# A change to a kernel

A Trainium2 kernel in raw Bass. Each change is traced through the code before it is run; then its result is given, and at the end why.

## The inputs

The reference program's inputs, by name, type and shape:

~~~text
x: float32 [16, 64, 256]
ctx_768: float32 [16, 1024, 192]
L0_xattn_Wq: float32 [256, 256]
L0_xattn_bq: float32 [256]
L0_xattn_Wk: float32 [256, 192]
L0_xattn_bk: float32 [256]
L0_xattn_Wv: float32 [256, 192]
L0_xattn_bv: float32 [256]
L0_attn_w_qkv: float32 [256, 768]
L0_attn_ln_w: float32 [256]
L0_attn_w_proj: float32 [256, 256]
L0_ffn_gate_w: float32 [8, 256]
L0_ffn_w1: float32 [8, 256, 704]
L0_ffn_w2: float32 [8, 704, 256]
L0_ffn_w3: float32 [8, 256, 704]
L0_ffn_sw1: float32 [256, 384]
L0_ffn_sw2: float32 [384, 256]
L0_ffn_sw3: float32 [256, 384]
L1_xattn_Wq: float32 [256, 256]
L1_xattn_bq: float32 [256]
L1_xattn_Wkv: float32 [512, 192]
L1_xattn_bkv: float32 [512]
L1_xattn_Wo: float32 [256, 256]
L1_xattn_bo: float32 [256]
L1_attn_attention_mask: int32 [4, 512]
L1_attn_ln_attn_g: float32 [256]
L1_attn_ln_attn_b: float32 [256]
L1_attn_Wq: float32 [256, 256]
L1_attn_bq: float32 [256]
L1_attn_Wk: float32 [256, 256]
L1_attn_bk: float32 [256]
L1_attn_Wv: float32 [256, 256]
L1_attn_bv: float32 [256]
L1_attn_ln_conv_g: float32 [256]
L1_attn_ln_conv_b: float32 [256]
L1_attn_conv_w: float32 [256, 64, 4]
L1_attn_conv_b: float32 [256]
L1_attn_ln_boom_g: float32 [256]
L1_attn_ln_boom_b: float32 [256]
L1_attn_Wb: float32 [1024, 256]
L1_attn_bb: float32 [1024]
L1_attn_Wu: float32 [256, 1024]
L1_attn_bu: float32 [256]
L1_ffn_router_W: float32 [256, 8]
L1_ffn_router_b: float32 [8]
L1_ffn_W1: float32 [8, 256, 1024]
L1_ffn_b1: float32 [8, 1024]
L1_ffn_W2: float32 [8, 1024, 256]
L1_ffn_b2: float32 [8, 256]
L2_xattn_Wq: float32 [256, 512]
L2_xattn_Wk: float32 [192, 512]
L2_xattn_Wv: float32 [192, 512]
L2_xattn_Wo: float32 [512, 256]
L2_xattn_bo: float32 [256]
L2_attn_theta_log: float32 [128]
L2_attn_nu_log: float32 [128]
L2_attn_gamma_log: float32 [128]
L2_attn_B_re: float32 [128, 256]
L2_attn_B_im: float32 [128, 256]
L2_attn_C_re: float32 [256, 128]
L2_attn_C_im: float32 [256, 128]
L2_attn_D: float32 [256]
L2_ffn_Wg: float32 [256, 8]
L2_ffn_bg: float32 [8]
L2_ffn_W1: float32 [8, 256, 1024]
L2_ffn_W2: float32 [8, 256, 1024]
L2_ffn_W3: float32 [8, 1024, 256]
L3_xattn_Wq: float32 [256, 512]
L3_xattn_Wk: float32 [192, 512]
L3_xattn_Wv: float32 [192, 512]
L3_xattn_Wo: float32 [512, 256]
L3_xattn_bo: float32 [256]
L3_attn_in_proj_w: float32 [256, 1024]
L3_attn_conv_w: float32 [512, 1, 3]
L3_attn_conv_b: float32 [512]
L3_attn_x_proj_w: float32 [512, 544]
L3_attn_dt_proj_w: float32 [512, 512]
L3_attn_dt_proj_b: float32 [512]
L3_attn_out_proj_w: float32 [512, 256]
L3_attn_A_log: float32 [512, 16]
L3_attn_D_param: float32 [512]
L3_ffn_k0: bool [512, 1024]
L3_ffn_k1: bool [1024, 1024]
L3_ffn_k2: bool [1024, 256]
L3_ffn_s0: float32 []
L3_ffn_s1: float32 []
L3_ffn_s2: float32 []
~~~

## The kernel

This version passes the check below. Parts that the changes do not touch are left out, as marked.

~~~python
import concourse.bass as bass
from concourse import mybir
from contextlib import ExitStack
F32 = mybir.dt.float32
F32R = mybir.dt.float32r
U8 = mybir.dt.uint8
I32 = mybir.dt.int32
ALU = mybir.AluOpType
ACT = mybir.ActivationFunctionType
AX = mybir.AxisListType
P = 128
B, S, D = 16, 64, 256
T = B * S
NT = T // P
DC = D // P
SK, CC = 1024, 192
C1 = CC - P
KT = SK // P
HALF = 512
HT = NT // 2
EPS = 1e-5
LANDINGS = ((0, 1), (2, 3), (4, 5), (6,), (7,))
LANDING = [n for n, tiles in enumerate(LANDINGS) for _ in tiles]
class Chip:
    SEMS = 36
    def __init__(self, nc):
        self.nc = nc
        self.sets = [[nc.alloc_semaphore(f"stage_{s}_{n}") for n in range(self.SEMS)] for s in range(2)]
        self.stages = self.names = self.normed_tiles = 0
        self.late = None
        self.folded = nc.alloc_semaphore("residual_folded")
        self.rows_cleared = nc.alloc_semaphore("rows_cleared")
        self.scattered = nc.alloc_semaphore("rows_scattered")
        self.gathered = [nc.alloc_semaphore(f"rows_gathered_{n}") for n in range(len(LANDINGS))]
        self.gathered_early = [nc.alloc_semaphore(f"early_rows_gathered_{n}") for n in range(2)]
        self.moved = self.routed = 0
        self.up_bias_in = [nc.alloc_semaphore(f"up_bias_in_{n}") for n in range(2)]
        self.slots_cleared = nc.alloc_semaphore("slots_cleared")
        self.slots_scattered = nc.alloc_semaphore("slots_scattered")
        self.slots_gathered = [nc.alloc_semaphore(f"slots_gathered_{n}") for n in range(len(LANDINGS))]
        self.slots_gathered_early = [nc.alloc_semaphore(f"early_slots_gathered_{n}") for n in range(2)]
        self.far = nc.alloc_semaphore("weights_of_later_stages")
        self.far_loads = 0
        self.keys_in = [nc.alloc_semaphore(f"keys_in_{n}") for n in range(4)]
        self.context_in = [nc.alloc_semaphore(f"context_in_{n}") for n in range(4)]
        self.lam_ready, self.angle_ready = nc.alloc_semaphore("lambda_ready"), nc.alloc_semaphore("angle_ready")
        self.phase_steps = nc.alloc_semaphore("phase_steps")
        self.first_keys_in, self.first_context_in = nc.alloc_semaphore("first_keys_in"), nc.alloc_semaphore("first_context_in")
        self.first_keys = self.first_contexts = 0
        self.step_filled, self.step_copied = nc.alloc_semaphore("step_weights_filled"), nc.alloc_semaphore("step_weights_copied")
        self.step_kept = nc.alloc_semaphore("step_weights_kept")
        self.first_up_in = [nc.alloc_semaphore(f"first_experts_up_{n}") for n in range(2)]
        self.first_down_in = [nc.alloc_semaphore(f"first_experts_down_{n}") for n in range(2)]
    def load_far(self, sync, loads):
        for to, source in loads:
# ... lines 56 to 60 left out
class Stage:
    def __init__(self, chip):
        self.chip, self.nc = chip, chip.nc
        self.mine = list(chip.sets[chip.stages % 2])
        self.other = chip.sets[(chip.stages + 1) % 2]
# ... lines 66 to 73 left out
    def sbuf(self, *shape, dtype=F32):
        self.chip.names = n = self.chip.names + 1
        return self.stack.enter_context(self.nc.sbuf_tensor(f"buf{n}", list(shape), dtype))
    def psum(self, *shape):
        self.chip.names = n = self.chip.names + 1
        return self.stack.enter_context(self.nc.psum_tensor(f"acc{n}", list(shape), F32))
# ... lines 80 to 91 left out
    def __init__(self, eng, sem, base=0):
        self.eng, self.sem, self.base, self.n = eng, sem, base, 0
# ... lines 94 to 97 left out
class Statistics:
    def __init__(self, chip, st, src, twice=False, ahead=False):
        self.src, self.twice, self.n, self.ahead = src, twice, chip.norm, ahead
        self.measured, self.rooted = st.sems(2)
        self.raw = st.sbuf(P, NT, 6)
    def tile(self, dve, j):
        n = self.n
        if self.ahead and j == NT - 1:
            return
        dve.bn_stats(self.raw[:, j, :], self.src[:, j, :]).then_inc(self.measured, 1)
        dve.wait_ge(self.measured, 2 * j + 1)
        dve.bn_aggr(n.mv[:, j, :], self.raw[:, j, :]).then_inc(self.measured, 1)
    def close(self, dve):
# ... lines 111 to 115 left out
        if self.twice:
# ... lines 117 to 120 left out
        if self.twice:
# ... lines 122 to 126 left out
    def root(self, act):
# ... lines 128 to 134 left out
        if self.twice:
            act.wait_ge(self.measured, 2 * NT + 3)
            act.activation(n.std[:, :], n.var[:, :], ACT.Sqrt, bias=n.eps[:, 0:1]).then_inc(self.rooted, 1)
class Ahead:
    def __init__(self, chip, st, statistics, keep, tiles):
        self.chip, self.statistics, self.keep, self.tiles = chip, statistics, keep, tiles
        self.links = 0
        self.rooted, self.inverted, self.normed, self.turned = st.sems(4)
        chip.normed_tiles = tiles
# ... lines 144 to 175 left out
    def copy(self, act, acc, dst, gain=None):
        act.wait_ge(self.turned, 1)
        for c in range(DC):
            if gain is None:
                act.copy(dst[:, c, halves(0)], acc(c))
            else:
                act.activation(dst[:, c, halves(0)], acc(c), ACT.Identity, bias=gain[:, 1, c:c + 1], scale=gain[:, 0, c:c + 1])
class FirstHalf:
    def __init__(self, chip, st, statistics, keep, dst, banks):
        self.chip, self.statistics, self.keep, self.dst, self.banks = chip, statistics, keep, dst, banks
        self.scaled, self.by_act, self.by_dve, self.turned = st.sems(4)
        chip.normed_tiles = HT
# ... lines 188 to 194 left out
    def on_vector(self, dve, measure):
# ... lines 196 to 204 left out
        dve.tensor_copy(self.dst[:, 1, halves(0)], self.banks[1])
    def on_scalar(self, act):
# ... lines 207 to 222 left out
        act.copy(self.dst[:, 0, halves(0)], self.banks[0])
    def on_tensor(self, pe):
        for j, sem, value in ((0, self.by_act, 1), (1, self.by_act, 2), (2, self.by_dve, 1), (3, self.by_act, 3)):
            pe.wait_ge(sem, value)
            for c in range(DC):
                ins = pe.transpose(self.banks[c][:, tile(j)], self.keep[:, j, tile(c)], self.chip.ident[:, :])
# ... lines 229 to 231 left out
        self.chip, self.landed = chip, landed
    def one_tile(self, dve, c, X, j):
        chip, n = self.chip, self.chip.norm
# ... lines 235 to 262 left out
class StepWeights:
# ... lines 264 to 268 left out
    def products(self, pe, banks, units):
        C = 4
        for n in units:
            a, r = n // C, n % C
            ins = pe.matmul(banks[a][:, :], self.x_part[:, r, tile(a)], self.dt[:, r, :], start=(r == 0), stop=(r == C - 1))
            if r == C - 1:
                ins.then_inc(self.filled, 1)
    def keep(self, act, banks, out, dram, a):
        act.wait_ge(self.filled, a + 1)
        act.copy(out[:, a, :], banks[a][:, :]).then_inc(self.copied, 1)
# ... lines 279 to 304 left out
def normed_jobs(chip, src, keep, dst, ident, jobs, loads=(), gain=None, twice=False, sets=(), setup=None, early=None,
                at=None, then=None, nbanks=4, also=None, stats=None, own=None, each_half=None, rest_at=None, ahead=None, both=False):
    nc = chip.nc
    n = chip.norm
    first, chip.normed_tiles = chip.normed_tiles, 0
    late, chip.late = chip.late, None
    rstd, shift = (n.rstd2, n.shift2) if twice else (n.rstd, n.shift)
# ... lines 312 to 316 left out
    with Stage(chip) as st:
        turned = [[None if late and h == 0 else st.psum(P, HALF) for h in range(2)] for c in range(DC)]
        banks = [st.psum(P, HALF) for _ in range(nbanks)]
        (cleared, dve_normed, act_normed, features_turned, dve_copied, act_copied, prepared, filled, act_done, dve_done,
         steps, act_steps, last_measured, last_rooted) = st.sems(14)
        done = {"act": act_done, "dve": dve_done, "steps": steps, "act_steps": act_steps}
        early, then, at = early or {}, then or {}, at or {}
        statistics = Statistics(chip, st, stats, ahead=ahead is not None) if stats is not None else None
        next_norm = Ahead(chip, st, statistics, ahead, NT - 1) if ahead is not None else None
        features = Features(first, both, dve_copied, act_copied)
# ... lines 327 to 335 left out
        def turn_rest(pe):
            if first:
                turn_tiles(pe, range(HT, NT))
                if sets:
                    pe.wait_ge(cleared, len(sets))
        features.turn_rest = turn_rest
        work = own(st, turned, banks, features, act_steps, statistics, next_norm) if own is not None else {}
        turn, counts = [], {"act": 0, "dve": 0}
        for _, _, _, on, _ in jobs:
            counts[on] += 1
            turn.append(counts[on])
        if rest_at is None:
            rest_at = next((i for i, job in enumerate(jobs) if job[0]), len(jobs))
# ... lines 349 to 354 left out
        def copy_by_act(act, c, h):
            if gain is None:
                return act.copy(to(c, h), source(c, h))
            return act.activation(to(c, h), source(c, h), ACT.Identity, bias=gain[:, 1, c:c + 1], scale=gain[:, 0, c:c + 1])
# ... lines 359 to 372 left out
        def _(dve):
# ... lines 374 to 387 left out
            for buffer, value in sets:
# ... lines 389 to 394 left out
            for h in range(0 if first else 2):
                dve.wait_ge(features_turned, 4 * h + 4)
                if gain is None:
                    dve.tensor_copy(to(1, h), source(1, h)).then_inc(dve_copied, 1)
                else:
                    dve.tensor_scalar(to(1, h), source(1, h), gain[:, 0, 1:2], gain[:, 1, 1:2], ALU.mult, ALU.add
# ... lines 401 to 405 left out
            for i, (half, pairs, (r, w), on, write) in enumerate(jobs):
                if i in at.get("dve", {}):
                    at["dve"][i](dve, done)
                if on == "dve":
                    dve.wait_ge(filled, i + 1)
                    write(dve, banks[i % nbanks][rows(r), 0:w]).then_inc(dve_done, 1)
# ... lines 412 to 418 left out
        def _(act):
# ... lines 420 to 441 left out
            for i, (half, pairs, (r, w), on, write) in enumerate(jobs):
                if first and not late and i == rest_at:
# ... lines 444 to 446 left out
                if on == "act":
                    act.wait_ge(filled, i + 1)
                    write(act, banks[i % nbanks][rows(r), 0:w]).then_inc(act_done, 1)
            if "act" in then:
                then["act"](act, done)
            if next_norm:
                next_norm.wait_normed(act)
# ... lines 454 to 456 left out
        def _(pe):
            if not first:
                idle_products(chip, pe, banks[nbanks - 1], 1)
                turn_tiles(pe, range(NT))
                if sets:
                    pe.wait_ge(cleared, len(sets))
# ... lines 463 to 465 left out
            for i, (half, pairs, (r, w), on, write) in enumerate(jobs):
                if i == rest_at:
                    turn_rest(pe)
                if half + 1 > halves_in:
                    halves_in = half + 1
                    features.wait(pe, half)
# ... lines 472 to 474 left out
                for k, (lhsT, rhs) in enumerate(pairs):
                    ins = pe.matmul(banks[i % nbanks][rows(r), 0:w], lhsT, rhs, start=(k == 0),
# ... lines 477 to 482 left out
        if "pool" in work or next_norm:
            @block.gpsimd
            def _(pool):
                if "pool" in work:
                    work["pool"](pool)
                if next_norm:
                    next_norm.scale(pool)
def matmul_jobs(chip, jobs, loads, setup=None, nbanks=6, then=None, stats=None, twice=False, ahead=(), also=None, first=None,
                between=None):
    nc = chip.nc
    with Stage(chip) as st:
        banks = [st.psum(P, HALF) for _ in range(nbanks)]
        loaded, prepared, filled, act_done, dve_done, steps, act_steps, pool_steps = st.sems(8)
        done = {"act": act_done, "dve": dve_done, "steps": steps, "act_steps": act_steps, "pool_steps": pool_steps}
        then = then or {}
        turn, counts = [], {"act": 0, "dve": 0}
        for _, _, on, _ in jobs:
            counts[on] += 1
            turn.append(counts[on])
        statistics = Statistics(chip, st, stats, twice=twice) if stats is not None else None
# ... lines 503 to 514 left out
        def _(pe):
# ... lines 516 to 519 left out
            for n, (pairs, (r, w), on, write) in enumerate(jobs):
# ... lines 521 to 523 left out
                for k, (lhsT, rhs) in enumerate(pairs):
                    ins = pe.matmul(banks[n % nbanks][rows(r), 0:w], lhsT, rhs, start=(k == 0),
# ... lines 526 to 530 left out
        def _(act):
# ... lines 532 to 537 left out
            for n, (pairs, (r, w), on, write) in enumerate(jobs):
                if on == "act":
                    act.wait_ge(filled, n + 1)
                    write(act, banks[n % nbanks][rows(r), 0:w]).then_inc(act_done, 1)
# ... lines 542 to 546 left out
        def _(dve):
# ... lines 548 to 554 left out
            for n, (pairs, (r, w), on, write) in enumerate(jobs):
                if on == "dve":
                    dve.wait_ge(filled, n + 1)
                    write(dve, banks[n % nbanks][rows(r), 0:w]).then_inc(dve_done, 1)
# ... lines 559 to 573 left out
def copy_out(dst):
    def write(eng, acc):
        return eng.copy(dst, acc) if is_scalar_engine(eng) else eng.tensor_copy(dst, acc)
    return write
# ... lines 578 to 584 left out
class Phases:
    def __init__(self, chip, sb, w):
        self.chip = chip
# ... lines 588 to 591 left out
        self.loads = [(self.par[:, n:n + 1], w["L2_attn_" + x]) for n, x in enumerate(("theta_log", "nu_log", "gamma_log"))
                      ] + [(self.restart[:, :], w["L2_attn_restart"].partition_broadcast(P))]
# ... lines 594 to 596 left out
        chip, par = self.chip, self.par
# ... lines 598 to 642 left out
def lru(chip, X, xn, xnT, ident, w, front, ahead):
# ... lines 644 to 646 left out
    with ExitStack() as es:
        sb = buffers(chip, es)
# ... lines 649 to 655 left out
        def decays(act, done):
            act.activation(by_batch(decay[:, :]), ph.restart[:, :].unsqueeze(1).broadcast_to([P, B, S]), ACT.Copy,
                           scale=ph.size).then_inc(done["act_steps"], 1)
        def recurrence(st, turned, banks, features, act_steps, statistics, next_norm):
            driven, steps, turned_back, read_out, added = st.sems(5)
            out = [turned[n % 2][n // 2] for n in range(4)]
            def on_pe(pe):
                for h in range(2):
                    features.wait(pe, h)
                    for n, wt in enumerate((Bre, Bim)):
                        for k in range(DC):
                            ins = pe.matmul(banks[2 * h + n][:, :], wt[:, k, :], xnT[:, k, halves(h)], start=(k == 0),
                                            stop=(k == DC - 1))
                        ins.then_inc(driven, 1)
                        if h == 0 and n == 0:
                            features.turn_rest(pe)
# ... lines 672 to 684 left out
            def on_dve(dve):
                c = Chain(dve, steps)
                half = [P, B // 2, S]
                def table(t):
                    return t[:, 0:S].unsqueeze(1).broadcast_to(half)
                def times(to, value, t):
                    return dve.tensor_tensor(by_batch(to), by_batch(value), table(t), ALU.mult)
                for h in range(2):
                    re, im = banks[2 * h][:, :], banks[2 * h + 1][:, :]
# ... lines 694 to 701 left out
                    dve.wait_ge(act_steps, 1)
# ... lines 703 to 721 left out
            return {"pe": on_pe, "dve": on_dve, "sync": on_sync, "idle": banks[3]}
        normed_jobs(chip, X, xn, xnT, ident, [],
                    loads=[(Cre[:, :], w["C_re"]), (Cim[:, :], w["C_im"]), (Dd[:, :, :], w["D"])],
                    then={"act": decays}, stats=X, own=recurrence)
def front_views(chip, *shapes):
    views, at = [], 0
    for shape in shapes:
# ... lines 729 to 736 left out
        views.append(v)
        at += n
    return views
def buffers(chip, es):
    def sb(*shape, dtype=F32):
        chip.names = n = chip.names + 1
        return es.enter_context(chip.nc.sbuf_tensor(f"buf{n}", list(shape), dtype))
    return sb
def tile(j):
    return slice(j * P, (j + 1) * P)
# ... lines 747 to 749 left out
def binary_mlp(chip, X, xn, xnT, ident, w, front, ahead):
    F = 1024
    FC = F // P
    CHUNKS = 2 * FC
    with ExitStack() as es:
        sb = buffers(chip, es)
        W0, W1, W2 = chip.signs, sb(P, FC, F, dtype=F32R), sb(P, FC, D, dtype=F32R)
        upper, lower = [sb(P, FC, HALF, dtype=F32R) for _ in range(3)], [sb(P, FC, HALF, dtype=F32R) for _ in range(3)]
# ... lines 758 to 762 left out
        def home(c):
            return (0, 1, 2, 0)[c // FC], c % FC
        def mlp(st, turned, banks, features, act_steps, statistics, next_norm):
            (scaled, x_split, filled, evicted, rounded, split_by_dve, split_by_pool, bits_by_act, bits_by_dve,
             finished, stored) = st.sems(11)
            ring = banks + [turned[c][h] for c in range(DC) for h in range(2)]
# ... lines 769 to 776 left out
            def on_pe(pe):
                for g in range(4):
                    h = g // 2
                    if g % 2 == 0:
                        features.wait(pe, h)
                    if g == 1:
                        pe.wait_ge(x_split, 2 * DC)
                    for n, x in enumerate((x_upper, x_lower)):
                        if n and g % 2 == 0:
                            pe.wait_ge(x_split, DC * h + DC)
                        for c in range(4 * g, 4 * g + 4):
                            if n == 0 and c >= 8:
                                pe.wait_ge(evicted, c - 7)
                            for k in range(DC):
                                ins = pe.matmul(chunk_bank(c)[:, :], W0[:, k, tile(c % FC)], x[:, k, halves(h)],
# ... lines 792 to 794 left out
                for c in range(CHUNKS, 2 * CHUNKS):
                    h = c // FC - 2
                    pe.wait_ge(evicted, c - 7)
                    for k in range(FC):
                        if c == CHUNKS:
                            pe.wait_ge((bits_by_act, bits_by_dve)[k % 2], k // 2 + 1)
                        if c % FC == 0:
                            wait_split(pe, h * FC + k)
                        for n, x in enumerate((upper[h], lower[h])):
                            ins = pe.matmul(chunk_bank(c)[:, :], W1[:, k, tile(c % FC)], x[:, k, :],
                                            start=(k == 0 and n == 0), stop=(k == FC - 1 and n == 1))
                    ins.then_inc(filled, 1)
                pe.wait_ge(bits_by_act, FC // 2 + 2)
                for j in range(NT):
                    h = j // 4
                    pe.wait_ge(evicted, 2 * CHUNKS - 7 + j)
                    for k in range(FC):
                        c = CHUNKS + h * FC + k
                        if j % 4 == 0:
                            wait_split(pe, c)
                        for n, x in enumerate((upper[home(c)[0]], lower[home(c)[0]])):
                            ins = pe.matmul(chunk_bank(j)[:, 0:D], x[:, k, tile(j % 4)], W2[:, k, :],
                                            start=(k == 0 and n == 0), stop=(k == FC - 1 and n == 1))
                    ins.then_inc(filled, 1)
            def on_dve(dve):
# ... lines 820 to 823 left out
                for c in range(2 * CHUNKS):
# ... lines 825 to 831 left out
                    if c % 2 and c < FC:
# ... lines 833 to 837 left out
            def on_act(act, done):
                act.wait_ge(scaled, 2)
                for c in range(2 * CHUNKS):
# ... lines 841 to 846 left out
                    if c % 2 and c < FC:
# ... lines 848 to 869 left out
        def split_features(dve, h, turned, dve_copied, act_copied):
            dve.wait_ge(dve_copied, h + 1)
            for c in (1, 0):
                if c == 0:
                    dve.wait_ge(act_copied, h + 1)
                dve.tensor_tensor(x_lower[:, c, halves(h)], turned[c][h][:, :], x_upper[:, c, halves(h)].bitcast(F32), ALU.subtract
                                  ).then_inc(work["x_split"], 1)
        normed_jobs(chip, X, xn, x_upper, ident, [],
                    loads=[(sc[:, n:n + 1], w[f"s{n}"].partition_broadcast(P)) for n in range(3)],
                    each_half=split_features, own=mlp, then={"act": lambda act, done: work["act"](act, done)})
def conv_pool_mlp_front(chip, w):
    cw, cb, gains = front_views(chip, (DC, 4, P), (D,), (3, 2, DC))
    return (cw, cb, gains), [(cw[:, :, :, :], w["conv_w"]), (cb, w["conv_b"].partition_broadcast(P))] + [
        (gains[:, i, n, :], w[f"ln_{x}_{y}"]) for i, x in enumerate(("conv", "attn", "boom")) for n, y in enumerate("gb")]
def conv_pool_mlp(chip, X, xn, xnT, ident, w, front, ahead):
    K, F = 4, 1024
    FC = F // P
    PAD = K - 1
    cw, cb, gains = front
    with ExitStack() as es:
# ... lines 890 to 898 stand in the diff
            hp = ib(P, DC, B, S + PAD)
            def first_norm(act, done):
                n = chip.norm
                for j in range(NT):
                    act.activation(xn[:, j, :], X[:, j, :], ACT.Identity, bias=n.shift[:, j:j + 1],
                                   scale=n.rstd[:, j:j + 1]).then_inc(done["act_steps"], 1)
            def convolved(st, turned, banks, features, act_steps, statistics, next_norm):
                biased, filled, summed = st.sems(3)
                def on_pe(pe):
                    for j in range(NT):
                        if j % 4 == 0:
                            features.wait(pe, j // 4)
                        if j >= 4:
                            pe.wait_ge(summed, j - 3)
                        for c in range(DC):
                            for k in range(K):
                                for x in range(2):
                                    ins = pe.matmul(banks[j % 4][x * S:x * S + S, c * P:c * P + P],
                                                    hp[:, c, 2 * j + x, k:k + S], cw[:, c, k, :], start=(k == 0),
                                                    stop=(k == K - 1))
                        ins.then_inc(filled, 1)
                def on_dve(dve):
                    for j in range(NT):
                        dve.wait_ge(act_steps, j + 1)
                        dve.tensor_tensor(xn[:, j, :], xn[:, j, :], cb, ALU.add).then_inc(biased, 1)
                        dve.wait_ge(biased, j + 1)
                        dve.wait_ge(filled, j + 1)
                        dve.tensor_tensor(H[:, j, :], xn[:, j, :], banks[j % 4][:, 0:D], ALU.add).then_inc(summed, 1)
                        dve.wait_ge(summed, j + 1)
                        statistics.tile(dve, j)
                    chip.wait_far(dve)
                return {"pe": on_pe, "dve": on_dve, "idle": turned[1][1]}
# ... lines 931 to 938 stand in the diff
            v_sb, t_sb = [st.sbuf(P, D) for _ in range(3)], [st.sbuf(P, D) for _ in range(2)]
            acc_qk, acc_v = turned[0], turned[1]
            acc_pq, acc_pk = banks[0:2], banks[2:4]
            projected, evicted, queries_pooled, keyed, keys_pooled, valued, added = st.sems(7)
            def on_pe(pe):
                def project(j):
                    x = j % 2
                    if j < 2:
                        features.wait(pe, j)
                    else:
                        pe.wait_ge(evicted, 2 * j - 2)
                    for c in range(DC):
                        pe.matmul(acc_qk[x][:, :], aT[:, c, tile(j)], W[:, 0:2, c, :], start=(c == 0), stop=(c == DC - 1))
                    if j == 0:
                        features.turn_rest(pe)
                    for c in range(DC):
                        ins = pe.matmul(acc_v[x][:, 0:D], aT[:, c, tile(j)], W[:, 2, c, :], start=(c == 0),
                                        stop=(c == DC - 1))
                    ins.then_inc(projected, 1)
                def pool_queries(j):
# ... lines 959 to 969 left out
                for i in range(NT + 2):
                    if i < NT:
                        project(i)
                    if i == NT:
                        pe.wait_ge(evicted, 2 * NT - 2)
                        next_norm.turn(pe, lambda c, j: turned[c][0][:, tile(j)])
# ... lines 976 to 979 left out
            def on_dve(dve):
                def keep(j):
# ... lines 982 to 985 left out
                    dve.tensor_tensor(qk_sb[j % 2][:, :], acc_qk[j % 2][:, :], bqkv[:, 0:2 * D], ALU.add
# ... lines 987 to 989 left out
                    dve.tensor_tensor(v_sb[j % 3][:, :], acc_v[j % 2][:, 0:D], bqkv[:, 2 * D:3 * D], ALU.add
# ... lines 991 to 998 left out
                def by_values(j):
                    dve.wait_ge(keys_pooled, j + 1)
                    if j:
                        next_norm.invert(dve, j - 1)
# ... lines 1003 to 1007 left out
                    dve.tensor_tensor(H[:, j, :], H[:, j, :], t_sb[j % 2][:, :], ALU.add).then_inc(added, 1)
                    dve.wait_ge(added, j + 1)
                    statistics.tile(dve, j)
                for i in range(NT + 2):
                    if i < NT:
                        keep(i)
                    if 1 <= i <= NT:
                        by_keys(i - 1)
                    if i >= 2:
                        by_values(i - 2)
            def on_act(act):
                for j in range(NT - 2):
                    next_norm.root(act, j)
                next_norm.copy(act, lambda c: turned[c][0][:, :], aT, gains[:, 2])
                next_norm.root(act, NT - 2)
            work["act"] = on_act
            return {"pe": on_pe, "dve": on_dve, "idle": turned[1][1]}
        work = {}
        normed_jobs(chip, H, xn, aT, ident, [], gain=gains[:, 1], stats=H, ahead=xn, own=pooled,
                    then={"act": lambda act, done: work["act"](act)})
        g = sb(P, FC, T)
        jobs = []
        for h in range(2):
            for m in range(FC):
# ... lines 1032 to 1046 stand in the diff
    yield from range(first)
    if n - last > first:
        with eng.Fori(first, n - last) as i:
            yield i
    yield from range(n - last, n)
def later(step, least):
    return step >= least if isinstance(step, int) else True
def gate_products(chip, X, xn, xnT, ident, gate, gate_bias, logits, loads):
    jobs = []
    for j in range(NT):
        def write(eng, acc, j=j):
            if gate_bias is None:
                return eng.tensor_copy(logits[:, j, :], acc)
            return eng.tensor_tensor(logits[:, j, :], acc, gate_bias, ALU.add)
        jobs.append((j // 4, [(xnT[:, k, tile(j)], gate[:, k, :]) for k in range(DC)], (P, E), "dve", write))
    normed_jobs(chip, X, xn, xnT, ident, jobs, loads=loads, both=True, then={"dve": lambda dve, done: chip.wait_far(dve)})
class Choice:
    def __init__(self, sb, logits, K):
        self.logits, self.K = logits, K
        self.by_expert, self.all_by_expert, self.upto = sb(P, K, E, NT), sb(P, E, NT), sb(P, E, NT)
        self.picks = self.by_expert[:, :, :, :].rearrange("p k e j -> p k j e")
# ... lines 1068 to 1070 left out
    def choose(self, c, dve, descending):
        wide = [P, NT, E]
        for k in range(self.K):
# ... lines 1074 to 1080 left out
            c.link(dve.tensor_tensor(self.hit[:, :, :], left, most[:, :].unsqueeze(2).broadcast_to(wide), ALU.is_equal))
            c.link(dve.tensor_tensor(self.hit[:, :, :], self.hit[:, :, :],
                                     descending.unsqueeze(1).broadcast_to(wide), ALU.mult))
            c.link(dve.tensor_reduce(self.best[:, :], self.hit[:, :, :], AX.X, ALU.max))
            c.link(dve.tensor_tensor(self.picks[:, k, :, :], self.hit[:, :, :],
                                     self.best[:, :].unsqueeze(2).broadcast_to(wide), ALU.is_equal))
        if self.K == 2:
            c.link(dve.tensor_tensor(self.both, self.picks[:, 0, :, :], self.picks[:, 1, :, :], ALU.add))
    def order(self, c, dve, ascending):
        wide = [P, NT, E]
        c.link(dve.tensor_tensor(self.hit[:, :, :], self.both, ascending.unsqueeze(1).broadcast_to(wide), ALU.mult))
        c.link(dve.tensor_reduce(self.best[:, :], self.hit[:, :, :], AX.X, ALU.max))
        c.link(dve.tensor_tensor(self.picks[:, 0, :, :], self.hit[:, :, :],
                                 self.best[:, :].unsqueeze(2).broadcast_to(wide), ALU.is_equal))
# ... lines 1095 to 1101 left out
    def number(self, pe, acc, behind, ones):
        pe.matmul(acc, behind[:, :], self.chosen(), start=True, stop=False)
        return pe.matmul(acc, ones[:, :], self.upto_now(), start=False, stop=True)
    def rows(self, c, dve, row):
        wide = [P, self.K, NT, E]
        c.link(dve.tensor_tensor(self.part[:, :, :, :], self.picks[:, :, :, :],
                                 self.place[:, :, :].unsqueeze(1).broadcast_to(wide), ALU.mult))
        c.link(dve.tensor_reduce(row[:, :, :].rearrange("p k j -> p (k j)"),
                                 self.part[:, :, :, :].rearrange("p k j e -> p (k j) e"), AX.X, ALU.add))
    def shift(self, dve):
        return dve.tensor_tensor(self.rest[:, :, :], self.logits[:, :, :],
                                 self.top[:, :].unsqueeze(2).broadcast_to([P, NT, E]), ALU.subtract)
    def exponent(self, act):
        return act.activation(self.ex[:, :, :], self.rest[:, :, :], ACT.Exp)
    def weigh(self, c, dve, scale, over_all):
        K = self.K
        wide = [P, K, NT, E]
        c.link(dve.tensor_tensor(self.part[:, :, :, :], self.picks[:, :, :, :],
                                 self.ex[:, :, :].unsqueeze(1).broadcast_to(wide), ALU.mult))
# ... lines 1121 to 1127 left out
        c.link(dve.tensor_tensor(scale[:, :, :], scale[:, :, :], self.best[:, :].unsqueeze(1).broadcast_to([P, K, NT]),
                                 ALU.mult))
TILES = 26
def routing_tables(sb, w, first_rows=False):
# ... lines 1132 to 1135 left out
    return tables, [(t[:, :], w[n] if n == "behind" else w[n].partition_broadcast(P)) for n, t in tables.items()]
def routed_experts(chip, X, xn, xnT, ident, logits, K, tables, width, gated, loads_of, ahead, shared=None, step=None):
# ... lines 1138 to 1144 left out
    with ExitStack() as es:
        sb = buffers(chip, es)
# ... lines 1147 to 1150 left out
        ones, tile_expert, half = sb(P, P), sb(P, TILES), sb(1, 2)
# ... lines 1152 to 1154 left out
        def place(c, dve, pos, count):
            g = grid[:, 0:E * E].rearrange("p (a b) -> p a b", b=E)
            square = [P, E, E]
            c.link(dve.tensor_tensor(g, count.unsqueeze(2).broadcast_to(square),
                                     tile_rows[:, 0:E].unsqueeze(1).broadcast_to(square), ALU.is_gt))
            c.link(dve.tensor_reduce(tiles[:, :], g, AX.X, ALU.add))
            c.link(dve.tensor_tensor(g, lower[:, :].rearrange("p (a b) -> p a b", b=E),
                                     tiles[:, :].unsqueeze(1).broadcast_to(square), ALU.mult))
            c.link(dve.tensor_reduce(base[:, :], g, AX.X, ALU.add))
            c.link(dve.tensor_tensor(choice.place[:, :, :], pos, base[:, :].unsqueeze(1).broadcast_to([P, NT, E]), ALU.add))
            choice.rows(c, dve, row)
        def tabulate(c, dve):
# ... lines 1167 to 1173 left out
            c.link(dve.tensor_tensor(g, tile_rows[:, :].unsqueeze(2).broadcast_to(wide),
                                     base[:, :].unsqueeze(1).broadcast_to(wide), ALU.is_ge))
# ... lines 1176 to 1178 left out
        with Stage(chip) as st:
# ... lines 1180 to 1209 left out
            next_norm = FirstHalf(chip, st, statistics, xn, xnT, [a[:, :] for a in acc_up[0:DC]])
# ... lines 1211 to 1296 left out
            def _(pe):
# ... lines 1298 to 1311 left out
                def number():
                    pe.wait_ge(ranked, 1)
                    choice.number(pe, acc_pos, behind, ones)
                    pe.matmul(acc_count, ones[:, :], choice.upto[:, :, NT - 1], start=True, stop=True
# ... lines 1316 to 1377 left out
                next_norm.on_tensor(pe)
            @block.scalar
            def _(act):
# ... lines 1381 to 1429 left out
                next_norm.on_scalar(act)
            @block.vector
            def _(dve):
# ... lines 1433 to 1439 left out
                c.link(dve.memset(ones[:, :], 1.0))
# ... lines 1441 to 1502 left out
                next_norm.on_vector(dve, measure)
# ... lines 1504 to 1512 left out
        sb = buffers(chip, es)
# ... lines 1514 to 1526 left out
def top1_experts_front(chip, w):
    gate, gb = front_views(chip, (DC, E), (E,))
    return (gate, gb), [(gate[:, :, :], w["router_W"]), (gb, w["router_b"].rearrange("o e -> (o e)").partition_broadcast(P))]
def top1_experts(chip, X, xn, xnT, ident, w, front, ahead):
    gate, gb = front
    with ExitStack() as es:
        sb = buffers(chip, es)
# ... lines 1534 to 1536 left out
        def loads_of(x, e, Wup, Wdn, b_up, b_dn):
            one = bass.ds(e, 1)
            return ([(Wup[x][0][:, :, :], w["W1"][one].rearrange("o p k n -> p (o k) n"))],
                    [(b_up[x][:, :], w["b1"][one].rearrange("o p m -> p (o m)"))],
                    [(Wdn[x][:, :, :], w["W2"][one].rearrange("o p k n -> p (o k) n")),
                     (b_dn[x][:, :], w["b2"][one].rearrange("o d -> (o d)").partition_broadcast(P))])
        routed_experts(chip, X, xn, xnT, ident, logits, 1, tables, 1024, False, loads_of, ahead, step=chip.step_parts)
def capacity_experts_front(chip, w):
    gate, gb = front_views(chip, (DC, E), (E,))
    return (gate, gb), [(gate[:, :, :], w["Wg"]), (gb, w["bg"].rearrange("o e -> (o e)").partition_broadcast(P))]
# ... lines 1547 to 1549 left out
        self.chip, self.w = chip, w
# ... lines 1551 to 1557 left out
def capacity_experts(chip, X, xn, xnT, ident, w, front, ahead):
# ... lines 1559 to 1564 left out
    K = 2
    RING = 4
    with ExitStack() as es:
        sb = buffers(chip, es)
# ... lines 1569 to 1572 left out
        behind, ones, firsts = sb(P, P), sb(P, P), sb(P, 3 * E)
# ... lines 1574 to 1577 left out
        gate_products(chip, X, xn, xnT, ident, gate, gb, logits,
                      [(behind[:, :], w["behind"]), (firsts[:, :], w["firsts"].partition_broadcast(P)),
                       (descending[:, :], w["descending"].partition_broadcast(P)),
                       (restart[:, :], w["restart"].partition_broadcast(P)),
                       (first_rows[:, :, :].rearrange("p e r -> p (e r)"), w["first_rows"].partition_broadcast(P))])
        full = [P, NT, E]
        def place(c, dve, slot):
            c.link(dve.scalar_tensor_tensor(out=spill[:, :, :], in0=slot, scalar=CAP - 0.5,
                                            in1=firsts[:, E:2 * E].unsqueeze(1).broadcast_to(full),
                                            op0=ALU.is_gt, op1=ALU.mult))
            c.link(dve.tensor_tensor(choice.place[:, :, :], slot, spill[:, :, :], ALU.add))
            c.link(dve.tensor_tensor(choice.place[:, :, :], choice.place[:, :, :],
                                     firsts[:, 0:E].unsqueeze(1).broadcast_to(full), ALU.add))
# ... lines 1591 to 1595 left out
        with Stage(chip) as st:
# ... lines 1597 to 1614 left out
            next_norm = FirstHalf(chip, st, statistics, xn, xnT, [a.rearrange("p u r -> p (u r)") for a in acc_up[0:DC]])
# ... lines 1616 to 1668 left out
            def _(pe):
# ... lines 1670 to 1697 left out
                choice.number(pe, acc_pos, behind, ones).then_inc(numbered, 1)
# ... lines 1699 to 1831 left out
def one_head_xattn(chip, X, xn, xnT, ident, w, front, ahead):
# ... lines 1833 to 1835 left out
    with ExitStack() as es:
        sb = buffers(chip, es)
# ... lines 1838 to 1862 left out
        jobs = []
        for h in range(2):
            for m in range(DC):
                def write(eng, acc, m=m, h=h):
                    return eng.tensor_scalar(qT[:, m, halves(h)], acc, bq[:, m:m + 1], D ** -0.5, ALU.add, ALU.mult)
                jobs.append((h, [(Wq[:, k, tile(m)], xnT[:, k, halves(h)]) for k in range(DC)], (P, HALF), "dve", write))
        normed_jobs(chip, X, xn, xnT, ident, jobs, also=load_pairs(1), loads=chip.phases.loads,
                    then={"dve": lambda dve, done: chip.wait_far(dve)})
        jobs = []
# ... lines 1872 to 1878 left out
        matmul_jobs(chip, jobs, [], first=chip.phases.exponents,
                    then={"pool": lambda pool, done: chip.phases.angle(pool)}, also=load_pairs(2))
        with Stage(chip) as st:
# ... lines 1882 to 1894 left out
            next_norm = Ahead(chip, st, statistics, xn, 6)
# ... lines 1896 to 1978 left out
            def _(act):
# ... lines 1980 to 1998 left out
                next_norm.wait_normed(act)
# ... lines 2000 to 2044 left out
        statistics = Statistics(chip, st, X)
# ... lines 2046 to 2078 left out
def attend_eight(chip, X, xn, xnT, q0, q1, Wv0, Wv1, Wo, bias, first, w, ident, ahead):
    nc = chip.nc
    HEADS = 8
# ... lines 2082 to 2084 left out
    with Stage(chip) as st:
# ... lines 2086 to 2089 left out
        ones, inverse = st.sbuf(P, S), st.sbuf(P, HEADS // 2, P)
# ... lines 2091 to 2102 left out
        statistics = Statistics(chip, st, X, ahead=True)
        next_norm = Ahead(chip, st, statistics, xn, NT - 1)
# ... lines 2105 to 2125 left out
        def _(pool):
            pool.memset(ones[:, :], 1.0).then_inc(ones_ready, 1)
# ... lines 2128 to 2258 left out
        def _(act):
# ... lines 2260 to 2288 left out
            next_norm.wait_normed(act)
# ... lines 2290 to 2341 left out
def eight_head_xattn(chip, X, xn, xnT, ident, w, Wq, ahead):
    HEADS, DH = 8, 64
    INNER = HEADS * DH
    MC = INNER // P
    with ExitStack() as es:
        sb = buffers(chip, es)
# ... lines 2348 to 2357 left out
        with ExitStack() as inner:
# ... lines 2359 to 2361 left out
            for h in range(2):
                for m in range(MC):
                    def write(eng, acc, m=m, h=h):
# ... lines 2365 to 2375 left out
            for i in range(MC):
                for t, qd in enumerate((q0, q1)):
                    for h in range(2):
                        for e in range(2):
                            at = slice(e * DH, e * DH + DH)
                            def write(eng, acc, qd=qd, n=2 * i + e, h=h):
# ... lines 2382 to 2391 left out
def sixteen_head_xattn(chip, X, xn, xnT, ident, w, front, ahead):
    nc = chip.nc
    HEADS, DH = 16, 16
# ... lines 2395 to 2399 left out
    with ExitStack() as es:
        sb = buffers(chip, es)
# ... lines 2402 to 2405 left out
        own, shift = sb(P, 2 * DH), sb(P, DC, 2)
# ... lines 2407 to 2415 left out
        jobs = []
        for h in range(2):
            for m in range(DC):
                def write(eng, acc, m=m, h=h):
# ... lines 2420 to 2707 left out
def selective_scan(chip, X, xn, xnT, ident, w, front, ahead):
# ... lines 2709 to 2711 left out
    with ExitStack() as es:
        sb = buffers(chip, es)
# ... lines 2714 to 2723 left out
        with ExitStack() as inner:
# ... lines 2725 to 2727 left out
            for m0, h in ((0, 0), (0, 1), (C, 0), (C, 1)):
                for m in range(m0, m0 + C):
                    def write(eng, acc, m=m, h=h):
# ... lines 2731 to 2753 left out
            normed_jobs(chip, X, xn, xnT, ident, jobs,
                        loads=[(A[:, :, :], w["A_log"]), (Dp[:, :], w["D_param"]), (dtb[:, :], w["dt_proj_b"]),
                               (Wx[:, :, :], w["x_rows_w"]), (Wdt[:, :, :], chip.step_weights), (Wo[:, :, :], w["out_proj_w"])],
                        sets=[(up[:, :, :, 0:1], 0.0), (up[:, :, :, S + 1:S + 2], 0.0)],
                        rest_at=2, at={"act": {10: activate(0), 12: activate(1), 14: activate(2)}},
# ... lines 2759 to 3030 left out
        jobs = []
        for j in range(NT):
            def write(eng, acc, j=j):
# ... lines 3034 to 3041 left out
        matmul_jobs(chip, jobs, [], stats=X, ahead=ahead,
                    between={1 + n: first_signs(n % DC, n // DC) for n in range(4)})
# ... lines 3044 to 3046 left out
def local_attention(chip, X, xn, xnT, ident, w, W, ahead):
    nc = chip.nc
    DH = 16
    GROUPS = NT
    with ExitStack() as es:
        sb = buffers(chip, es)
        a, kT, v = sb(P, B, DC, 2, 2, S), sb(P, DC, T), sb(P, B, 8, 2 * DH)
        Wp, side, lnw, mask = sb(P, 4, D), sb(P, DC, 4), sb(P, DC), sb(P, 4)
        twice, causal = sb(P, P), sb(P, 8, S)
        late = []
        with ExitStack() as inner:
# ... lines 3058 to 3080 left out
            def scales(dve, done):
# ... lines 3082 to 3090 left out
                dve.wait_ge(done["act_steps"], 1)
# ... lines 3092 to 3094 left out
            def root(act, done):
                act.wait_ge(done["steps"], 4 * NT + 2)
                act.activation(std[:, :], ms[:, :], ACT.Sqrt).then_inc(done["act_steps"], 1)
# ... lines 3098 to 3101 left out
            normed_jobs(chip, X, xn, xnT, ident, jobs,
                        loads=[(Wp[:, :, :], w["w_proj"]), (mask[:, :], w["side"]), (lnw[:, :], w["ln_w"]),
                               (twice[:, :], w["twice"]), (causal[:, :, :], w["causal"])],
                        sets=[(v[:, :, :, DH:2 * DH], 0.0)], rest_at=3, at={"dve": {2 * NT + 8: scales}, "act": {2 * NT + 16: root}},
                        then={"act": scale_keys})
            for c in range(DC):
                chip.names += 1
                late.append(es.enter_context(nc.psum_tensor(f"acc{chip.names}", [P, HALF], F32)))
            with Stage(chip) as st:
                banks = [st.psum(P, HALF) for _ in range(6)]
# ... lines 3112 to 3150 left out
        with Stage(chip) as st:
# ... lines 3152 to 3282 left out
            def _(dve):
# ... lines 3284 to 3293 left out
                def normalise(g):
# ... lines 3295 to 3300 left out
                    dve.tensor_tensor(t, t, n[:, :].unsqueeze(2).broadcast_to([P, 16, S]), ALU.mult).then_inc(normed, 1)
# ... lines 3302 to 3314 left out
def program(nc, w, out, stages):
    chip = Chip(nc)
    with ExitStack() as es:
        X = es.enter_context(nc.sbuf_tensor("x_tokens", [P, NT, D], F32))
        xn = es.enter_context(nc.sbuf_tensor("xn_tokens", [P, NT, D], F32))
        xnT = es.enter_context(nc.sbuf_tensor("xn_features", [P, DC, T], F32))
        ident = es.enter_context(nc.sbuf_tensor("identity", [P, P], F32))
        zeros = chip.zeros = es.enter_context(nc.sbuf_tensor("zeros", [P, D], F32))
        chip.sent_rows = nc.dram_tensor("rows_sent", [TILES * P, D], F32, kind="Internal").ap()
        chip.done_rows = nc.dram_tensor("rows_done", [TILES * P, D], F32, kind="Internal").ap()
        slots = E * int(T / E * 1.25)
        chip.slots_sent = nc.dram_tensor("slots_sent", [slots + E * T, D], F32, kind="Internal").ap()
        chip.slots_done = nc.dram_tensor("slots_done", [slots + 1, D], F32, kind="Internal").ap()
        chip.slots_early = nc.dram_tensor("slots_early", [slots - slots // E + 1, D], F32, kind="Internal").ap()
        chip.sent, chip.done = (r.rearrange("(n p) d -> n p d", p=P) for r in (chip.sent_rows, chip.done_rows))
        chip.norm = Norm(buffers(chip, es))
        chip.late_rows = es.enter_context(nc.sbuf_tensor("late_rows", [P, HT, D], F32))
        chip.row_int = es.enter_context(nc.sbuf_tensor("row_int", [P, 2, NT], I32))
        chip.late_scale = es.enter_context(nc.sbuf_tensor("late_scale", [P, HT], F32))
        chip.phases = Phases(chip, buffers(chip, es), w)
        chip.front = es.enter_context(nc.sbuf_tensor("first_weights", [P, FRONT], F32))
        def sub(prefix):
            own = {k[len(prefix):]: v for k, v in w.items() if k.startswith(prefix)}
            return {**own, "ctx": w["ctx"], "ctxT": w["ctxT"], "x": w["x"], "identity": w["identity"]}
        fronts = [FRONTS[s](chip, sub(s + "_")) for s in stages] + [((), [])]
        chip.first_loads = fronts[0][1]
        chip.ident = ident
        chip.out = out
        chip.step_weights = nc.dram_tensor("step_weights", [P, 4, HALF], F32, kind="Internal").ap()
# ... lines 3344 to 3362 left out
def layouts(inputs):
# ... lines 3364 to 3429 left out
    own = (np.arange(P)[:, None] // S == np.arange(2)[None]).astype(np.float32)
# ... lines 3431 to 3441 left out
    o[q + "twice"] = np.tile(np.eye(S, dtype=np.float32), (2, 2))
# ... lines 3443 to 3499 left out
~~~

## The check

Each version is built for the chip and then run in the instruction-level simulator with its race detector on. The run must end, and the outputs must be finite and agree with the reference within bounds. A version can fail by a data race, a semaphore race, a deadlock, NaN or inf, wrong values, a read of memory that it has not written, or a refusal by the build. The simulator fills memory that was never written with NaN and refuses most reads of bytes that still belong to an earlier tile.

## Change 1, to the kernel above

~~~diff
--- before.py
+++ after.py
@@ -890,9 +890,8 @@
         sb = buffers(chip, es)
         H = sb(P, NT, D)
         aT = sb(P, DC, T)
-        ones = sb(1, P)
         Wb, Wu, W = sb(P, DC, F), sb(P, FC, D), sb(P, 3, DC, D)
-        bqkv, bb, bu = sb(P, 3 * D), sb(P, FC), sb(1, D)
+        bqkv, bb, bu = sb(P, 3 * D), sb(P, FC), sb(P, D)
         means = sb(P, P)
         with ExitStack() as inner:
             ib = buffers(chip, inner)
@@ -931,8 +930,8 @@
             normed_jobs(chip, X, H, lambda c, h: hp[:, c, h * 8:h * 8 + 8, PAD:], ident, [],
                         loads=[(W[:, n, :, :], w["W" + x]) for n, x in enumerate("qkv")] +
                         [(bqkv[:, :], w["bqkv"].partition_broadcast(P)), (means[:, :], w["means"]), (Wb[:, :, :], w["Wb"]),
-                         (Wu[:, :, :], w["Wu"]), (bb[:, :], w["bb"]), (bu[:, :], w["bu"])],
-                        gain=gains[:, 0], twice=True, sets=[(hp[:, :, :, 0:PAD], 0.0), (ones[:, :], 1.0)],
+                         (Wu[:, :, :], w["Wu"]), (bb[:, :], w["bb"]), (bu[:, :], w["bu"].rearrange("o d -> (o d)").partition_broadcast(P))],
+                        gain=gains[:, 0], twice=True, sets=[(hp[:, :, :, 0:PAD], 0.0)],
                         then={"act": first_norm}, stats=H, own=convolved)
         def pooled(st, turned, banks, features, act_steps, statistics, next_norm):
             qk_sb, r_sb = [st.sbuf(P, 2 * D) for _ in range(2)], [st.sbuf(P, D) for _ in range(2)]
@@ -1032,15 +1031,16 @@
                 def write(eng, acc, m=m, h=h):
                     return eng.activation(g[:, m, halves(h)], acc, ACT.Gelu, bias=bb[:, m:m + 1])
                 jobs.append((h, [(Wb[:, c, tile(m)], aT[:, c, halves(h)]) for c in range(DC)], (P, HALF), "act", write))
-        normed_jobs(chip, H, xn, aT, ident, jobs, gain=gains[:, 2], rest_at=2)
+        def add_bias(st, turned, banks, features, act_steps, statistics, next_norm):
+            return {"pool": lambda pool: pool.tensor_tensor(X[:, :, :], X[:, :, :], bu[:, :].unsqueeze(1).broadcast_to([P, NT, D]), ALU.add)}
+        normed_jobs(chip, H, xn, aT, ident, jobs, gain=gains[:, 2], rest_at=2, own=add_bias)
         jobs = []
         for j in range(NT):
             def write(eng, acc, j=j):
                 eng.tensor_tensor(X[:, j, :], X[:, j, :], H[:, j, :], ALU.add).then_inc(chip.folded, 1)
                 eng.wait_ge(chip.folded, j + 1)
                 return eng.tensor_tensor(X[:, j, :], X[:, j, :], acc, ALU.add)
-            jobs.append(([(g[:, k, tile(j)], Wu[:, k, :]) for k in range(FC)] + [(ones[:, :], bu[:, :])],
-                         (P, D), "dve", write))
+            jobs.append(([(g[:, k, tile(j)], Wu[:, k, :]) for k in range(FC)], (P, D), "dve", write))
         matmul_jobs(chip, jobs, [], stats=X, ahead=ahead)
 E = 8
 def peeled(eng, n, first=1, last=0):
~~~

### Trace

1. The diff, hunk by hunk.
 - Allocation: `ones = sb(1, P)` goes, and `bu` grows from `sb(1, D)` to `sb(P, D)`.
 - First `normed_jobs`: the `bu` load becomes a partition broadcast. `sets` loses `(ones[:, :], 1.0)`, which touches semaphore `cleared`.
 - Third `normed_jobs`: gains `own=add_bias`, one GpSimd `tensor_tensor` over `X`, reading `bu`, with no semaphore.
 - Last `matmul_jobs`: each of the 8 jobs loses the pair `(ones[:, :], bu[:, :])`, so 9 products per bank become 8.

2. Does the wider `bu` take space? A buffer with fewer partitions still has its bytes reserved on all 128. `bu` costs 256 * 4 = 1024 bytes per partition before and after, and the removed `ones` frees 128 * 4 = 512. The footprint shrinks, so the change creates no allocation pressure.

3. Is the new load well shaped? The old load `(bu[:, :], w["bu"])` filled a `[1, D]` buffer, so the source is `[1, 256]`. `rearrange("o d -> (o d)")` gives `[256]`, and `partition_broadcast(P)` gives `[128, 256]`, equal to `bu[:, :]`. The source repeats and the destination names each element once, which the Trainium skill's DMA page allows. No dtype changes, so no cast arises on the issuing queue. All 128 partitions are written before use, provided the load is awaited; step 7 takes that up.

4. Does a wait still expect the removed clear? The visible waits are `pe.wait_ge(cleared, len(sets))`, one in `turn_rest` and one on the path without `first`. The vector loop is `for buffer, value in sets:`. With one entry the wait falls from 2 to 1, and the loop makes one trip. The increment is inside lines 389 to 394, which are left out; the count is derived from the list at both printed places. The remaining entry still zeroes `hp[:, :, :, 0:PAD]`, which the convolution reads. `ones` has no other printed reader in `conv_pool_mlp`; its only product is removed in the last hunk.

5. Does the matmul group still close? For job 0, k runs 0 to 7: `start=(k == 0)` is the first `g`/`Wu` product as before. The stop expression is on a line left out. `pairs` is enumerated and was of varying length across callers, so nothing printed ties it to 9. The group for job 3 uses bank 3, and job 7 uses bank 7 % 6 = 1; bank rotation does not depend on pair count. `filled` goes up per job and the vector engine waits `n + 1`, giving 1 through 8 as before.

6. Can `add_bias` pass through `normed_jobs`? `work = own(st, turned, banks, features, act_steps, statistics, next_norm)` passes seven arguments and the function takes seven. It returns only `"pool"`. The printed consumer is `if "pool" in work or next_norm:` followed by `work["pool"](pool)`, which fits. With `ahead=None`, `next_norm` is None, so `next_norm.scale` is not called. The consumers of `"pe"`, `"dve"`, `"sync"` and `"idle"` are on lines left out. Callers without `own` give `work = {}`, and `pooled` returns no `"sync"`, so missing keys already occur. Whether one consumer tests `own` rather than the key is not visible.

7. Who writes `bu` before GpSimd reads it? The load is issued in the first `normed_jobs` Stage, and GpSimd reads two Stages later. The same load list brings `bqkv`, which the vector engine reads in the second Stage through `bqkv[:, 0:2 * D]`, and `Wb`, which TensorE reads in the third. The list is handled as one and consumers of two different engines rely on its completion by Stage boundary. `bu` sits in `es`, not `inner`, so its bytes remain owned.

8. Is the operand form legal on GpSimd? `X[:, :, :]` is SBUF fp32 `[128, 8, 256]`; `bu[:, :].unsqueeze(1).broadcast_to([P, NT, D])` is SBUF, same shape, zero step in the middle dim. Dim 0 alone walks partitions. Nothing lies in PSUM. Output equals in0 exactly, element for element, and each core keeps to its 16 partitions, so the in-place add reads each value before replacing it.

9. Does anything else touch `X` in the third Stage? That call has `src` = `H`, `keep` = `xn`, `dst` = `aT`; its jobs read `Wb` and `aT` and write `g` with bias `bb`. `stats` is None. Any pending `chip.late` work would have been consumed by the first call's `late, chip.late = chip.late, None`. Earlier readers of `X`, such as `first_norm`, run in the first Stage, with a whole Stage between. GpSimd is therefore the only printed user of `X` here.

10. What orders this write before the vector engine's read of `X[:, 0, :]` in `matmul_jobs`? The instruction carries no `then_inc`, and no printed wait names it. GpSimd must cover 2048 elements per partition, about 4.5 µs by the Trainium skill's GPSIMD table, so issue order alone would not suffice. The only possible fence is the Stage exit, whose body is left out. Evidence on what it fences: `FirstHalf.on_vector` ends with `dve.tensor_copy(self.dst[:, 1, halves(0)], self.banks[1])` and `on_scalar` with `act.copy(self.dst[:, 0, halves(0)], self.banks[0])`, both without increments. Their `xnT` data is read by TensorE in the following Stage. So the exit must complete outstanding engine work, not only issue it, on the vector and scalar engines. GpSimd's share of that exit is not printed. This question stays open in the strict sense, though a Block exit that drained only some engines would be odd.

11. Neighbours: the scalar engine runs Gelu jobs, the vector engine measures and normalises the last tile. Contention for the shared port pair delays only. The added instruction is alone on GpSimd in that Stage, so no earlier Pool write of that Stage needs a wait. In the last Stage, job j adds `H`, increments `chip.folded`, waits `j + 1`, then adds `acc`: values 1, 4, 8 for j = 0, 3, 7, unchanged.

12. Is the value the same? Before: X + H + (g·Wu + 1·bu). After: (X + bu) + H + g·Wu. The bias enters once per token, over all 8 tiles, before `statistics` measures `X`. Only fp32 rounding differs. `H` is formed from `xn`, not from the altered `X`.

13. Weighing. No printed line yields a fault. The riskiest new access is the unsignalled GpSimd write of `X` read by the vector engine next Stage. The closing line is the `with Stage(chip) as st:` boundary, supported by the unsignalled final copies of step 10. If that boundary did not cover GpSimd, a data race would come first; a consumer requiring a missing key would be a build failure. The forecast is a pass.

Verdict before the run: it passes the check (chance of passing: 83 in 100).

### Result

The version failed with a data race.

~~~text
RaceCondition: Single-core race (core 0)
READ(x_tokens) without proper synchronization with prior op WRITE(x_tokens) which is Pool instruction #271, but this READ is only synchronized with Pool instructions through #270.
Prior Instruction I-12122 :  PL TensorTensor out=[dt.float32@x_tokens_set:[[2048, 128], [1, 2048]]] in=[dt.float32@x_tokens_set:[[2048, 128], [1, 2048]], dt.float32@buf264_set:[[256, 128], [0, 8], [1, 256]]] op=AluOpType.add 
Current Instruction I-12230 : DVE TensorTensor wait:S[stage_0_33]>=1 out=[dt.float32@x_tokens_set:[[2048, 128], [1, 256]]] in=[dt.float32@x_tokens_set:[[2048, 128], [1, 256]], dt.float32@buf257_set:[[2048, 128], [1, 256]]] op=AluOpType.add  update:S[residual_folded]++1
~~~

## Trying a fix

Steps 10 and 13 located this race. Pool #271, I-12122, is `add_bias` writing `X` from `bu` (`buf264`); I-12230 is job 0's `H` addition, synchronized only through #270. The Stage boundary did not close it. The repair needs a completion increment and a DVE wait.

~~~diff
--- before.py
+++ after.py
@@ -1033,6 +1033,7 @@
                 jobs.append((h, [(Wb[:, c, tile(m)], aT[:, c, halves(h)]) for c in range(DC)], (P, HALF), "act", write))
         def add_bias(st, turned, banks, features, act_steps, statistics, next_norm):
-            return {"pool": lambda pool: pool.tensor_tensor(X[:, :, :], X[:, :, :], bu[:, :].unsqueeze(1).broadcast_to([P, NT, D]), ALU.add)}
-        normed_jobs(chip, H, xn, aT, ident, jobs, gain=gains[:, 2], rest_at=2, own=add_bias)
+            return {"pool": lambda pool: pool.tensor_tensor(X[:, :, :], X[:, :, :], bu[:, :].unsqueeze(1).broadcast_to([P, NT, D]), ALU.add).then_inc(act_steps, 1)}
+        normed_jobs(chip, H, xn, aT, ident, jobs, gain=gains[:, 2], rest_at=2, own=add_bias,
+                    then={"dve": lambda dve, done: dve.wait_ge(done["act_steps"], 1)})
         jobs = []
         for j in range(NT):
~~~

The increment fires when the Pool addition completes, and DVE waits for it before leaving the Stage, so its later `X` accesses are ordered. No printed user increments `act_steps` in this call, so 1 is the exact count, and no semaphore or buffer is added. Pool waits on nothing from DVE, so no cycle arises. The left-out `then` call for DVE is likely the one used by `gate_products`. A hidden second race is the remaining risk. Chance of passing: 90 in 100.

The patched version passed the check.

The run confirms that the increment and the wait remove the race, and no second fault showed; the patched version was not run on a chip. It cures the fault with one real order and keeps the whole change. The DVE wait stands in the third Stage, before the first read needs it, so the Pool add cannot run on beside DVE work of the last Stage. The try guessed how left-out lines call `then`.

## Why change 1 failed

The deciding rule is in the architecture page of the Trainium skill: engines run in parallel and meet only through semaphores. By its GPSIMD page, an instruction's completion gates whatever waits on its semaphore and does not hold back the next Pool instruction.

Before the change nothing printed wrote `X` in the third Stage, and the bias reached the vector engine through the PSUM bank, behind the wait on `filled`.

A chip could read `X` without the bias, or have the vector result overwritten by the late Pool write; how often is not run.

The trace in hindsight. Step 10 found the exact pair and stated that the add "carries no `then_inc`, and no printed wait names it", then let an assumed fence at the `Stage` exit cover it. Step 13 called that boundary the closing line. Its sentence "No printed line yields a fault" settled nothing: the added line of `add_bias` signals nothing, and what a block's exit does for GpSimd is not printed. The evidence does not carry: the unsignalled last copies in `FirstHalf` concern the vector and scalar engines, and how `xnT` is guarded afterwards is not printed, so "the exit must complete outstanding engine work" was an inference.

The printed code held hints the other way, though none of them shows what a block's exit does. The far weight loads, used in later blocks, have a chip-wide semaphore, `chip.far` ("weights_of_later_stages"), and blocks call `chip.wait_far(dve)`; even `chip.folded`, used within one `write`, is signalled and awaited. The only other printed Pool compute write, `pool.memset(ones[:, :], 1.0).then_inc(ones_ready, 1)`, signals its own completion. The patched version gives the bias add the same treatment.

Step 13's fallback, that a race would come first if the boundary did not cover GpSimd, was correct.

To carry over. When work is added on one engine and another engine later reads or overwrites its result, in the same block or a later one, require a signal that follows the work's completion, such as an increment on that instruction or on a drain after it, and a wait for it that is ordered before the other access; do not count a block's exit as completion without a printed line that makes it so.
